# Graph network with edge messages, dense adjacency layers and graph convolutions

A Trainium2 kernel in raw Bass, and a series of changes to it. Each change is traced through the code, then its result is given.

The sync engine loads the two factors of six matrix products into `stage[m % 2]`, the Tensor engine multiplies them into banks 1 to 4, and the Scalar engine copies each product to `folded`, from which the sync engine stores it. Between these folds the edges are sorted: for each of 28 groups the Vector engine makes one-hots, the Scalar engine scales them by keys, and `place` multiplies them into banks 5 to 7, through rings of three buffers. The result becomes `slot_row`, from which Pool gathers edge rows, end points and node rows for 85 edge steps, and dense node layers and graph convolutions follow. SBUF tensors stand at fixed offsets in regions such as `pre`, `hot_at`, `late_sort` and `loop`, several of which overlay each other. Semaphores alone order the engines.

## The inputs

The reference program's inputs, by name, type and shape:

~~~text
x: float32 [625, 512]
src: int32 [20625]
dst: int32 [20625]
edge_attr_128: float32 [20625, 128]
L0_gnn_We1: float32 [128, 512]
L0_gnn_be1: float32 [512]
L0_gnn_We2: float32 [512, 512]
L0_gnn_be2: float32 [512]
L0_gnn_Wn1: float32 [512, 512]
L0_gnn_bn1: float32 [512]
L0_gnn_Wn2: float32 [512, 512]
L0_gnn_bn2: float32 [512]
L1_gnn_W_init: float32 [512, 512]
L1_gnn_W_fwd: float32 [3, 512, 512]
L1_gnn_W_bwd: float32 [3, 512, 512]
L1_gnn_W_self: float32 [3, 512, 1536]
L2_gnn_W: float32 [512, 512]
L2_gnn_b: float32 [512]
L3_gnn_W1: float32 [512, 256]
L3_gnn_b1: float32 [256]
L3_gnn_W2: float32 [256, 128]
L3_gnn_b2: float32 [128]
L3_gnn_W3: float32 [128, 128]
L3_gnn_b3: float32 [128]
L3_gnn_W4: float32 [512, 512]
L3_gnn_b4: float32 [512]
~~~

## The kernel

This version passes the check below. Parts that the changes do not touch are left out, as marked.

~~~python
from contextlib import ExitStack
import concourse.bass as bass
from concourse import mybir
F32 = mybir.dt.float32
F32R = mybir.dt.float32r
BF16 = mybir.dt.bfloat16
F16 = mybir.dt.float16
I32 = mybir.dt.int32
ALU = mybir.AluOpType
ACT = mybir.ActivationFunctionType
AX = mybir.AxisListType.X
P = 128
N = 625
C = 5
NC = N // C
NP = N + 1
HALF = (314, 312)
F = 512
K = F // P
E = 20625
R = 128
EP = 125
ET = E // EP
PAIR = 2 * P
STEPS = (E + C * (PAIR - 1)) // PAIR
TILES = 2 * STEPS
FOLDS = 6
GROUP = 6
GROUPS = (ET + GROUP - 1) // GROUP
ETP = GROUPS * GROUP
HOT_RING = 3
AFTER = (((), (0,), (1, 2), (3, 4)), ((5, 6), (7,), (8, 9), (10,)), ((11, 12), (13,), (14, 15), (16,)),
         ((17, 18), (19,), (20, 21), (22,)), ((23, 24), (25,), (26, 27), ()), ((), (), (), ()))
REGION = 256
KEY_ONE, KEY_SHIFT, KEY_P = 127 << 10, 13, 7
LAYERS = 3
W1C, W2C, W3C = 256, 128, 128
UNITS = [("aggT", 5, 5), ("mlp1", 8, 16), ("adjT", 10, 11), ("mlp2", 5, 0), ("h1T", 5, 5), ("init", 15, 10),
         ("large", 1, 0), ("degrow", 4, 0), ("layer0", 31, 26), ("layer1", 31, 26), ("layer2", 21, 16),
         ("h2T", 5, 5), ("lin2", 5, 5), ("conv2", 5, 0), ("sumrow", 2, 2), ("h3T", 5, 5), ("lin_a", 5, 5),
         ("conv_a", 4, 8), ("lin_b", 5, 5), ("conv_b", 2, 4), ("lin_c", 5, 5), ("conv_c", 2, 4), ("last", 5, 0)]
WOVEN, OUT_AT, TURN_AT = [], [0] * C, [0] * C
_at = 0
for _c in range(C + 1):
    if _c < C:
        WOVEN.append(("out", _c, _at))
        OUT_AT[_c] = _at
# ... lines 48 to 52 left out
OUT_END, WOVEN_UNITS = OUT_AT[C - 1] + 1, _at
UNIT, ACTS = {}, {}
# ... lines 55 to 58 left out
LAYER_UNITS, LAYER_ACTS = 31, 26
WEIGHT_TIMES = (0, 8)
NC_BYTES = C * F * 4
EPS = 1e-5
class Step:
    def __init__(self, reg, c):
        self.reg, self.c = reg, c
    def at(self, k):
        return Step(self.reg, self.c + k)
    @property
    def slot(self):
        return self.c % 2
    def count(self, per, add=0):
        if self.reg is None:
            return per * self.c + add
        return self.reg * (2 * per) + (per * self.c + add)
    def rounds(self, per):
        if self.reg is None:
            return per * (self.c // 2 + 1)
        return self.reg * per + per * (self.c // 2 + 1)
    def wait(self, eng, sem, per, add=0):
        if self.reg is not None or per * self.c + add > 0:
            eng.wait_ge(sem, self.count(per, add))
def steps(eng, n, body, lead=2):
    pairs = (n - 3 - lead) // 2
    for c in range(lead):
        body(Step(None, c))
    with eng.Fori(0, pairs) as i:
        body(Step(i, lead))
        body(Step(i, lead + 1))
    for c in range(lead + 2 * pairs, n):
        body(Step(None, c))
def build(nc, a, out):
    with ExitStack() as ctx:
        def sem(name):
            return ctx.enter_context(nc.semaphore(name))
        base = (nc.sbuf_base + 63) // 64 * 64
        end = nc.sbuf_usable_end
        ctx.enter_context(nc.sbuf_tensor("arena", [P, end - base - 64], mybir.dt.uint8))
        size = {F32: 4, F32R: 4, I32: 4, BF16: 2, F16: 2}
        class Region:
            def __init__(self, at):
                self.at = at
            def __call__(self, name, shape, dt):
                n = size[dt]
                for s in shape[1:]:
                    n *= s
                t = nc.alloc_sbuf_tensor_at(name, shape, dt, offset=self.at)
                self.at += (n + 31) // 32 * 32
                assert self.at <= end, (name, self.at, end)
                return t
# ... lines 110 to 162 left out
        s32 = loop("s32", [P, K, PAIR], F32)
        s_hi = [loop(f"s_hi{i}", [P, K, PAIR], F32R) for i in range(2)]
        s_lo = [loop(f"s_lo{i}", [P, K, PAIR], F32R) for i in range(2)]
        msg = [loop(f"msg{j}", [P, F], F32) for j in range(2)]
        m_hi = [loop(f"m_hi{i}", [P, 2, F], F32R) for i in range(2)]
        m_lo = [loop(f"m_lo{i}", [P, 2, F], F32R) for i in range(2)]
        oh_src = [loop(f"oh_src{i}", [P, 2, NC + 1], F32R) for i in range(2)]
        oh_srcb = [loop(f"oh_srcb{i}", [P, 2, NC + 1], BF16) for i in range(2)]
        oh_dst = [loop(f"oh_dst{i}", [P, 2, NP], BF16) for i in range(2)]
        pre = Region(main.at)
        spare = Region(w_hi_at)
        stage = [r(f"stage{i}", [P, 2, K, F], F32) for i, r in enumerate((pre, spare))]
        assert spare.at <= keep.at
        end_rows = pre("end_rows", [EP, ET, 2], I32)
        no_end = pre("no_end", [1, 2], I32)
        lo16 = pre("lo16", [EP, ETP], F16)
        hi16 = pre("hi16", [EP, ETP], F16)
        iota_lo = pre("iota_lo", [EP, P, 2], F16)
        iota_hi = pre("iota_hi", [EP, TILES, 2], F16)
        keys = pre("keys", [EP, GROUPS], I32)
        key_no = pre("key_no", [EP, GROUPS], I32)
        region_no = pre("region_no", [P, GROUP, TILES], F16)
        tile_no = pre("tile_no", [P, TILES], F32)
        counts32 = pre("counts32", [EP, C], F32)
        total_i = pre("total_i", [P, C], I32)
        chunks_i = pre("chunks_i", [P, C], I32)
        chunks_f = pre("chunks_f", [P, C], F32)
        upto = pre("upto", [P, C], F32)
        first = pre("first", [P, C], F32)
        first_tile = pre("first_tile", [P, C], F32)
        offset = pre("offset", [EP, C], F32)
        zeros5 = pre("zeros5", [P, C], F32)
        bucket_f = [pre(f"bucket_f{i}", [P, TILES], F32) for i in range(2)]
        late_sort, hot_at = Region(pre.at), Region(pre.at)
        zeros = pre("zeros", [EP, ET], F32)
        reach = pre("reach", [EP, C + 1, ET], F32)
        pos_at = Region(pre.at)
        member = pre("member", [EP, C, ET], F32)
        pos_f = pos_at("pos_f", [EP, ET], F32)
        pos_i = pos_at("pos_i", [EP, ET], I32)
        pos_lo = pos_at("pos_lo", [EP, ET], I32)
        pos_hi = pos_at("pos_hi", [EP, ET], I32)
        rank = pre("rank", [EP, C, ET], F32)
        before = pre("before", [P, P], F32)
        ones32 = pre("ones32", [P, P], F32)
        src_i = pre("src_i", [EP, ET], I32)
        dst_i = pre("dst_i", [EP, ET], I32)
        src_f = pre("src_f", [EP, ET], F32)
        hot_lo = [hot_at(f"hot_lo{i}", [EP, GROUP // 2, P, 2], F16) for i in range(HOT_RING)]
        hot_hi = [hot_at(f"hot_hi{i}", [EP, GROUP // 2, TILES, 2], F16) for i in range(HOT_RING)]
        marked = [hot_at(f"marked{i}", [EP, GROUP // 2, P, 2], F16) for i in range(HOT_RING)]
        tail_pre = Region(max(pre.at, hot_at.at, loop.at))
        folded = [tail_pre(f"folded{i}", [P, K, F], F32) for i in range(2)]
        assert tail_pre.at - 2 * K * F * 4 >= loop.at
        region_of = late_sort("region_of", [P, GROUP, TILES], F32)
        key = late_sort("key", [P, TILES], F32)
        key_p = late_sort("key_p", [P, TILES], I32)
        key_t = late_sort("key_t", [P, TILES], I32)
        number = [late_sort(f"number{i}", [P, TILES], F32) for i in range(3)]
        assert late_sort.at <= tail_pre.at - 2 * K * F * 4
        node = Region(keep.at)
        z_hi = [None, None]
        z_lo = [None, None]
        z_hi[0] = node("zf_hi", [P, K, NP], F32R)
# ... lines 227 to 255 left out
        ps = ctx.enter_context(nc.psum_tensor("ps", [P, 8, 512], F32))
        h_dram = nc.dram_tensor("h_dram", [N, F], F32, kind="Internal").ap()
        ends_dram = nc.dram_tensor("ends_dram", [E + 1, 2], I32, kind="Internal").ap()
        fold_dram = nc.dram_tensor("fold_dram", [FOLDS, P, K * F], F32, kind="Internal").ap()
        x_in, edges_in, dst_in, small_in, h_saved = sem("x_in"), sem("edges_in"), sem("dst_in"), sem("small_in"), sem("h_saved")
        late_small_in = sem("late_small_in")
        consts_ready = sem("consts_ready")
        ln_stats, ln_act, ln_coef = sem("ln_stats"), sem("ln_act"), sem("ln_coef")
        res_ready = sem("res_ready")
        edge_weights_in, node_weights_in = sem("edge_weights_in"), sem("node_weights_in")
        weights_hi, weights_lo = sem("weights_hi"), sem("weights_lo")
        stage_in = [sem(f"stage_in{i}") for i in range(2)]
        fold_mm, fold_ev = sem("fold_mm"), sem("fold_ev")
        fold_st = [sem(f"fold_st{i}") for i in range(2)]
        sort_step, rank_mm, counts_ready = sem("sort_step"), sem("rank_mm"), sem("counts_ready")
        perm_zeroed, hots_lo_made, hots_hi_made, marks_made, perm_mm = (
            sem("perm_zeroed"), sem("hots_lo_made"), sem("hots_hi_made"), sem("marks_made"), sem("perm_mm"))
        perm_out, pos_ready, keys_ready = sem("perm_out"), sem("pos_ready"), sem("keys_ready")
        ends_in = [sem(f"ends_in{i}") for i in range(2)]
        ends_packed, ends_saved = sem("ends_packed"), sem("ends_saved")
        nodes_known = sem("nodes_known")
        table_ready, picked, picks_landed = sem("table_ready"), sem("picked"), sem("picks_landed")
        ends_ready = sem("ends_ready")
        rbf_in = [sem(f"rbf_in{i}") for i in range(2)]
        xg_in = [sem(f"xg_in{i}") for i in range(2)]
# ... lines 281 to 293 left out
        WEIGHTS = ((we2_hi, we2_lo, we2_raw), (we1_hi, we1_lo, we1_raw),
# ... lines 295 to 297 left out
        def _(sp):
            sp.dma_start(src_i[:], a["src"]).then_inc(edges_in, 16)
            sp.dma_start(dst_i[:], a["dst"]).then_inc(dst_in, 16)
            def load_factors(m):
                for part, w in enumerate((a["fold_a"], a["fold_b"])):
                    sp.dma_start(stage[m % 2][:, part].rearrange("p k f -> p (k f)"), w[m]).then_inc(stage_in[m % 2], 16)
            def save_product(m):
                sp.wait_ge(fold_ev, (m + 1) * K)
                sp.dma_start(fold_dram[m], folded[m % 2][:].rearrange("p k f -> p (k f)")).then_inc(fold_st[m % 2], 16)
# ... lines 307 to 309 left out
            sp.wait_ge(ends_packed, 4)
            sp.dma_start(ends_dram[0:1], no_end[:]).then_inc(ends_saved, 16)
            sp.dma_start(ends_dram[1:].rearrange("(p t) w -> p (t w)", p=EP),
                         end_rows[:].rearrange("p t w -> p (t w)")).then_inc(ends_saved, 16)
            sp.wait_ge(fold_mm, K)
            load_factors(2)
            save_product(0)
            sp.dma_start(we2_raw[:].rearrange("p k f -> p (k f)"), a["we2"]).then_inc(edge_weights_in, 16)
            sp.dma_start(we1_raw[:], a["we1"]).then_inc(edge_weights_in, 16)
            sp.dma_start(be1[:], a["be1"]).then_inc(small_in, 16)
            sp.dma_start(row_a[:], a["be2"].to_broadcast([P, F])).then_inc(small_in, 16)
            for m in range(3, FOLDS):
                sp.wait_ge(fold_mm, K * (m - 1))
                load_factors(m)
                save_product(m - 2)
                if m == 4:
                    sp.wait_ge(ln_act, 1 + C)
                    sp.dma_start(h_dram.rearrange("(c p) f -> p c f", p=NC), h32[:]).then_inc(h_saved, 16)
            for m in range(FOLDS - 2, FOLDS):
                save_product(m)
            sp.wait_ge(fold_mm, K * FOLDS)
            for i in range(3):
                sp.dma_start(w_raw[i][:].rearrange("p k f -> p (k f)"), a["nodew"][i]).then_inc(node_weights_in, 16)
            sp.dma_start(bn1[:], a["bn1"]).then_inc(late_small_in, 16)
            sp.dma_start(conv_bias[:], a["conv_bias"]).then_inc(late_small_in, 16)
            sp.dma_start(row_b[:], a["bn2"].to_broadcast([P, F])).then_inc(late_small_in, 16)
            sp.wait_ge(flushed, 2 * STEPS)
            for i in range(2):
                sp.wait_ge(fold_st[i], 16 * FOLDS // 2)
            sources = []
            for l in range(LAYERS):
# ... lines 341 to 359 left out
        def _(pool):
            pool.memset(ones32[:], 1.0).then_inc(consts_ready, 1)
            pool.memset(zeros[:], 0.0).then_inc(consts_ready, 1)
            pool.memset(zeros5[:], 0.0).then_inc(consts_ready, 1)
# ... lines 364 to 369 left out
            pool.iota(iota_hi[:], pattern=[[1, TILES], [0, 2]], base=0, channel_multiplier=0,
                      allow_small_or_imprecise_dtypes=True).then_inc(consts_ready, 1)
            pool.iota(key_no[:], pattern=[[1 << KEY_P, GROUPS]], base=KEY_ONE, channel_multiplier=1).then_inc(consts_ready, 1)
            pool.iota(tile_no[:], pattern=[[1, TILES]], base=0, channel_multiplier=0,
                      allow_small_or_imprecise_dtypes=True).then_inc(consts_ready, 1)
# ... lines 375 to 384 left out
                      allow_small_or_imprecise_dtypes=True).then_inc(consts_ready, 1)
            pool.iota(iota_s[:], pattern=[[1, NC + 1]], base=0, channel_multiplier=0,
                      allow_small_or_imprecise_dtypes=True).then_inc(consts_ready, 1)
            pool.iota(iota_d[:], pattern=[[1, NP]], base=0, channel_multiplier=0,
                      allow_small_or_imprecise_dtypes=True).then_inc(consts_ready, 1)
            pool.wait_ge(consts_ready, 13)
            pool.affine_select(out=ident[:], in_=ident[:], compare_op=ALU.not_equal, fill=1.0,
                               base=0, pattern=[[-1, P]], channel_multiplier=1).then_inc(consts_ready, 1)
            pool.memset(ones[:].bitcast(F32), 1.0).then_inc(consts_ready, 1)
            pool.memset(acc_agg[:], 0.0).then_inc(consts_ready, 1)
            pool.memset(acc_adj[:], 0.0).then_inc(consts_ready, 1)
            pool.wait_ge(table_ready, 2)
            pool.wait_ge(fold_mm, K * (FOLDS - 1))
            pool.wait_ge(h_saved, 16)
            pool.wait_ge(ends_saved, 32)
            def pick_edges(t):
                t.wait(pool, rT_mm, 1, -1)
                t.wait(pool, ends_ready, 1, -1)
                pool.tensor_copy(edge_picks[t.slot][:], slot_row[:, bass.ds(t.count(2), 2)]).then_inc(picked, 1)
            def pick_nodes(t):
                t.wait(pool, msg_ready, 2, -2)
                pool.wait_ge(ends_in[t.slot], t.rounds(32))
                pool.sem_inc(nodes_known, 1)
                pool.tensor_copy(node_picks[t.slot][:], end_ids[t.slot][:, :, 1]).then_inc(picked, 1)
            def gather_edges(t):
                for j in range(2):
                    pool.indirect_dma_start(
                        rbf[t.slot][:, j], None, a["edge"],
                        bass.IndirectOffsetOnAxis(ap=edge_picks[t.slot][:, j, 0:1], axis=0)).then_inc(rbf_in[t.slot], 16)
                for j in range(2):
                    pool.indirect_dma_start(
                        end_ids[t.slot][:, j], None, ends_dram,
                        bass.IndirectOffsetOnAxis(ap=edge_picks[t.slot][:, j, 1:2], axis=0)).then_inc(ends_in[t.slot], 16)
            def gather_nodes(t):
                for j in range(2):
                    pool.indirect_dma_start(
                        xg[t.slot][:, j], None, h_dram,
                        bass.IndirectOffsetOnAxis(ap=node_picks[t.slot][:, j:j + 1], axis=0)).then_inc(xg_in[t.slot], 16)
# ... lines 423 to 433 left out
            def edge_step(t):
                def within(k):
                    return t.reg is not None or t.c + k < STEPS
                if within(3):
                    pick_edges(t.at(3))
                if within(1):
                    pick_nodes(t.at(1))
                    pool.wait_ge(picked, t.count(2, 6) if within(3) else t.c + STEPS + 2)
                    pool.sem_inc(picks_landed, 1)
                    gather_nodes(t.at(1))
# ... lines 444 to 455 left out
            pool.wait_ge(act_done, ACTS["adjT"] + 2 * C + 1)
            pool.tensor_tensor(adj_lo[0][:], acc3, adj_hi[0][:], op=ALU.subtract).then_inc(adj_split, 1)
            def add_loops():
                pool.wait_ge(filled, UNIT["layer2"] + 16)
# ... lines 460 to 471 left out
                for c in range(C):
                    d = slice(c * NC, c * NC + NC)
                    pool.tensor_tensor(adj_lo[0][:, c, d], diag[:, 1, c], adj_hi[0][:, c, d],
                                       op=ALU.subtract).then_inc(adj_self, 1)
            for j in range(3 * (LAYERS + 1)):
                if j == 3 * LAYERS:
# ... lines 478 to 482 left out
                pool.tensor_tensor(w_lo[j % 3][:].rearrange("p k f -> p (k f)"), wstage[:],
                                   w_hi[j % 3][:].rearrange("p k f -> p (k f)"), op=ALU.subtract).then_inc(w_split, 1)
        @block.scalar
        def _(act):
            act.wait_ge(consts_ready, 8)
            def norm(k):
                act.wait_ge(ln_stats, 2 * C * (k + 1))
                act.activation(std[:], mv[:, :, 1], ACT.Sqrt, bias=eps_col[0:NC, :]).then_inc(ln_act, 1)
                act.wait_ge(ln_coef, 2 * (k + 1))
                for c in range(C):
                    act.activation(h32[:, c], x_res[:, c], ACT.Relu, bias=shift[:, c:c + 1],
                                   scale=rstd[:, c:c + 1]).then_inc(ln_act, 1)
            def weights_high(start, end):
                for i in range(start, end):
                    if i < 2:
                        act.wait_ge(edge_weights_in, 32)
                    else:
                        act.wait_ge(node_weights_in, 48)
                    act.activation(WEIGHTS[i][0][:], WEIGHTS[i][2][:], ACT.Copy).then_inc(weights_hi, 1)
            def mark(i):
                act.wait_ge(keys_ready, 1)
                act.wait_ge(hots_lo_made, i + 1)
                act.activation(marked[i % HOT_RING][:], hot_lo[i % HOT_RING][:], ACT.Copy,
                               scale=keys[:, i:i + 1].bitcast(F32)).then_inc(marks_made, 1)
            def product_out(m, u):
                if u == 0 and m >= 2:
                    act.wait_ge(fold_st[m % 2], 16 * (m // 2))
                act.wait_ge(fold_mm, m * K + u + 1)
                act.activation(folded[m % 2][:, u], ps[:, 1 + u], ACT.Copy).then_inc(fold_ev, 1)
            for m in range(FOLDS):
                for u in range(K):
                    for i in AFTER[m][u]:
                        mark(i)
                    if (m, u) == (2, 1):
                        norm(0)
                    if (m, u) == (3, 1):
                        weights_high(0, 2)
                    product_out(m, u)
            def rows_hi(t):
                s = t.slot
                act.wait_ge(rT_mm, t.count(1, 1))
                t.wait(act, z1_mm, 2, -2)
                act.activation(rT_hi[s][:], ps[:, 0, 0:PAIR], ACT.Copy).then_inc(rT_hi_ready, 1)
            def silu(t):
                s = t.slot
                t.wait(act, s_lo_ready, 1)
# ... lines 529 to 534 left out
                t.wait(act, feat_mm, 2, -2)
                act.activation(s_hi[s][:], s32[:], ACT.Copy).then_inc(s_hi_ready, 1)
            def message_hi(t, j):
                s = t.slot
                act.wait_ge(msg_ready, t.count(2, j + 1))
                t.wait(act, scat_mm, 2, -2)
                act.activation(m_hi[s][:, j], msg[j][:], ACT.Copy).then_inc(m_hi_ready, 1)
            def seed(j):
                act.activation(ps[:, 3 + j], row_a[:], ACT.Copy).then_inc(seeded, 1)
            def widen_hots(t):
                s = t.slot
                act.wait_ge(hots_ready, t.count(3, 1))
                t.wait(act, scat_mm, 2, -2)
                act.activation(oh_src[s][:], oh_srcb[s][:], ACT.Copy).then_inc(oh_src_ready, 1)
            act.wait_ge(small_in, 32)
            act.wait_ge(fold_ev, K * FOLDS)
            seed(0)
            seed(1)
# ... lines 553 to 570 left out
            steps(act, STEPS, edge_step)
            def copy_units(stage_name, n, view, func=ACT.Copy):
                for i in range(n):
                    act.wait_ge(filled, UNIT[stage_name] + i + 1)
                    dst, src = view(i)
                    act.activation(dst, src, func).then_inc(act_done, 1)
            def bank(u):
                return ps[:, u % 8]
            def turned(stage_name):
                return lambda c: (ht_hi[:, :, c * NC:c * NC + NC],
                                  bank(UNIT[stage_name] + c)[:, 0:K * NC].rearrange("p (k n) -> p k n", k=K))
# ... lines 582 to 584 left out
            for i in range(2 * K):
# ... lines 586 to 592 left out
                act.wait_ge(act_done, ACTS["mlp1"] + 2 * i + 1)
                act.activation(s1_hi[:, g, cols], z32[:, i % 2, 0:w], ACT.Copy).then_inc(act_done, 1)
            def adjT_hi(i):
                j, part = i // 2, i % 2
                cols = slice(0, 4 * NC) if part == 0 else slice(4 * NC, N)
                w = 4 * NC if part == 0 else NC
                return adj_hi[1][:, j, cols], bank(UNIT["adjT"] + i)[0:NC, 0:w]
            copy_units("adjT", 2 * C, adjT_hi)
            act.activation(adj_hi[0][:], acc3, ACT.Copy).then_inc(act_done, 1)
            norm(1)
            copy_units("h1T", C, turned("h1T"))
            def out_and_turned(count, bank_of):
                for what, c, at in WOVEN:
# ... lines 606 to 609 left out
                    else:
                        act.activation(ht_hi[:, :, c * NC:c * NC + NC],
                                       b[:, 0:K * NC].rearrange("p (k n) -> p k n", k=K),
                                       ACT.Copy).then_inc(act_done, 1)
            out_and_turned(lambda n: UNIT["init"] + n, lambda n: bank(UNIT["init"] + n))
            def weight_high(slot, j):
                act.wait_ge(wstage_in, 16 * j + 16)
                act.activation(w_hi[slot][:].rearrange("p k f -> p (k f)"), wstage[:], ACT.Copy).then_inc(w_split, 1)
            def layer(l, last):
                def count(n):
                    return l * LAYER_UNITS + (UNIT["layer0"] + n)
                for i in range(16):
# ... lines 622 to 626 left out
                    act.wait_ge(freed, count(i + 1))
                    act.activation(z_hi[d][:, f, cols], z32[:, i % 2, 0:w], ACT.Copy).then_inc(act_done, 1)
                weight_high(2, l * 3 + 2)
                if last:
# ... lines 631 to 641 left out
            for c in range(C):
                act.wait_ge(freed, UNIT["lin2"] + c + 1)
                act.activation(h_hi[:, c], g32[:, c], ACT.Copy, scale=dinv_col[:, 0, c:c + 1]).then_inc(act_done, 1)
            weight_high(1, 3 * LAYERS + 1)
            for half in range(2):
# ... lines 647 to 652 left out
            def conv(name, lin, f0, chunks):
# ... lines 654 to 658 left out
                for i in range(2 * chunks):
# ... lines 660 to 667 left out
                    act.wait_ge(act_done, ACTS[name] + 2 * i + 1)
                    act.activation(ht_hi[:, f, cols], relu32[:, i % 2, 0:w], ACT.Copy).then_inc(act_done, 1)
            conv("conv_a", "lin_a", 0, 2)
            conv("conv_b", "lin_b", 2, 1)
            conv("conv_c", "lin_c", 3, 1)
        @block.tensor
        def _(pe):
            def three(outp, left, right, start, stop):
                (lh, ll), (rh, rl) = left, right
                pe.matmul(outp, lh, rh, start=start, stop=False)
                pe.matmul(outp, lh, rl, start=False, stop=False)
                return pe.matmul(outp, ll, rh, start=False, stop=stop)
            def onto(outp, left, right):
                (lh, ll), (rh, rl) = left, right
                pe.matmul(outp, lh, rh, start=False, stop=False, skip_group_check=True)
                pe.matmul(outp, lh, rl, start=False, stop=False, skip_group_check=True)
                return pe.matmul(outp, ll, rh, start=False, stop=False, skip_group_check=True)
            def by_exact(outp, left, right, start, stop):
                (lh, ll), (rh, _) = left, right
                pe.matmul(outp, lh, rh, start=start, stop=False)
                return pe.matmul(outp, ll, rh, start=False, stop=stop)
            def exact_by(outp, left, right, start, stop):
                (lh, _), (rh, rl) = left, right
                pe.matmul(outp, lh, rh, start=start, stop=False)
                return pe.matmul(outp, lh, rl, start=False, stop=stop)
            pe.wait_ge(consts_ready, 5)
            pe.wait_ge(counts_ready, 1)
            pe.matmul(ps[0:EP, 0, 0:C], before[0:EP, 0:EP], counts32[:], start=True, stop=True).then_inc(rank_mm, 1)
            pe.matmul(ps[:, 0, 8:8 + C], ones32[0:EP, :], counts32[:], start=True, stop=True).then_inc(rank_mm, 1)
            def place(i):
                pe.wait_ge(hots_hi_made, i + 1)
                pe.wait_ge(marks_made, i + 1)
                r = i % HOT_RING
                for j in range(min(GROUP, ET - i * GROUP)):
                    mm = pe.matmul(ps[:, 5 + j // 2, j % 2 * REGION:j % 2 * REGION + TILES],
                                   marked[r][:, j // 2, :, j % 2], hot_hi[r][:, j // 2, :, j % 2],
                                   start=False, stop=False, skip_group_check=True)
                mm.then_inc(perm_mm, 1)
            def fold(m, u):
                f = slice(u * P, u * P + P)
                pe.wait_ge(stage_in[m % 2], 32 * (m // 2 + 1))
                if m > 0:
                    pe.wait_ge(fold_ev, (m - 1) * K + u + 1)
                for k in range(K):
                    mm = pe.matmul(ps[:, 1 + u], stage[m % 2][:, 0, k, f], stage[m % 2][:, 1, k],
                                   start=k == 0, stop=k == K - 1)
                mm.then_inc(fold_mm, 1)
            pe.wait_ge(perm_zeroed, 1)
            for m in range(FOLDS):
                for u in range(K):
                    fold(m, u)
                    for i in AFTER[m][u]:
                        place(i)
            def turn_rows(t):
                s = t.slot
                pe.wait_ge(rbf_in[s], t.rounds(32))
                t.wait(pe, rT_lo_ready, 1)
                pe.transpose(ps[:, 0, 0:P], rbf[s][:, 0], ident[:])
                pe.transpose(ps[:, 0, P:PAIR], rbf[s][:, 1], ident[:]).then_inc(rT_mm, 1)
# ... lines 727 to 737 left out
            def second_layer(t, j):
                s = t.slot
                e = slice(j * P, j * P + P)
                pe.wait_ge(s_hi_ready, t.count(1, 1))
                pe.wait_ge(s_lo_ready, t.count(1, 1))
                pe.wait_ge(seeded, t.count(2, j + 1))
                for k in range(K):
                    mm = onto(ps[:, 3 + j], (s_hi[s][:, k, e], s_lo[s][:, k, e]), (we2_hi[:, k], we2_lo[:, k]))
                mm.then_inc(feat_mm, 1)
# ... lines 747 to 765 left out
            turn_rows(Step(None, 0))
            pe.wait_ge(fold_ev, K * FOLDS)
            pe.wait_ge(weights_hi, 2)
            pe.wait_ge(weights_lo, 2)
            first_layer(Step(None, 0))
            turn_rows(Step(None, 1))
            def edge_step(t):
                if t.reg is not None or t.c + 1 < STEPS:
                    first_layer(t.at(1))
                second_layer(t, 0)
                if t.reg is not None or t.c + 2 < STEPS:
                    turn_rows(t.at(2))
                second_layer(t, 1)
                if t.reg is not None or t.c > 0:
                    scatter(t.at(-1))
            steps(pe, STEPS, edge_step)
            scatter(Step(None, STEPS - 1))
            def unit(u):
                if u >= 8:
                    pe.wait_ge(freed, u - 7)
                return ps[:, u % 8]
            def turn(stage_name, src, ready, *need):
                for c in range(C):
                    pe.wait_ge(ready, need[0] + c if len(need) == 1 else need[0])
                    b = unit(UNIT[stage_name] + c)
                    for k in range(K):
                        mm = pe.transpose(b[:, k * NC:k * NC + NC], src(c, k), ident[0:NC, 0:NC])
                    mm.then_inc(filled, 1)
            def halves(i):
                w = HALF[i % 2]
                return slice((i % 2) * HALF[0], (i % 2) * HALF[0] + w), w
            def ht(k, c):
                n = slice(c * NC, c * NC + NC)
                return ht_hi[:, k, n], ht_lo[:, k, n]
# ... lines 800 to 811 left out
            def after_turn(stage_name):
                return lambda c: (ACTS[stage_name] + c + 1, UNIT[stage_name] + c + 1)
# ... lines 814 to 859 left out
            def init_chunk(c, b):
                pe.wait_ge(act_done, ACTS["h1T"] + c + 1)
                pe.wait_ge(freed, UNIT["h1T"] + c + 1)
                for k in range(K):
                    mm = three(b[0:NC], ht(k, c), (w_hi[2][:, k], w_lo[2][:, k]), k == 0, k == K - 1)
                return mm
# ... lines 866 to 878 left out
                def count(n):
                    return l * LAYER_UNITS + (UNIT["layer0"] + n)
                def layer_unit(n):
                    pe.wait_ge(freed, count(n - 6 if n < 8 else n - 7))
                    return ps[:, n % 8]
# ... lines 884 to 966 left out
            def after_conv(name, chunks):
                return lambda c: (ACTS[name] + 2 * (2 * chunks - (c < 2)), UNIT[name] + 2 * chunks - (c < 2))
# ... lines 969 to 977 left out
        def _(dve):
            def bank(u):
                return ps[:, u % 8]
            def row_stats(c):
                dve.bn_stats(stats[:, c], x_res[:, c]).then_inc(ln_stats, 1)
            def norm(k):
                dve.wait_ge(ln_stats, 2 * C * k + C)
                for c in range(C):
                    dve.bn_aggr(mv[:, c], stats[:, c]).then_inc(ln_stats, 1)
                dve.wait_ge(ln_act, (1 + C) * k + 1)
                dve.reciprocal(rstd[:], std[:]).then_inc(ln_coef, 1)
                dve.wait_ge(ln_coef, 2 * k + 1)
                dve.scalar_tensor_tensor(out=shift[:], in0=mv[:, :, 0], scalar=-1.0, in1=rstd[:],
                                         op0=ALU.mult, op1=ALU.mult).then_inc(ln_coef, 1)
            chain = [0]
            def link(ins):
                chain[0] += 1
                ins.then_inc(sort_step, 1)
                dve.wait_ge(sort_step, chain[0])
# ... lines 997 to 1010 left out
            dve.wait_ge(rows_part, 2 * C + 3)
            dve.tensor_copy(counts32[:], rank[:, :, ET - 1]).then_inc(counts_ready, 1)
            dve.wait_ge(rank_mm, 2)
            link(dve.tensor_scalar(total_i[:], ps[:, 0, 8:8 + C], float(PAIR - 1), None, ALU.add))
# ... lines 1015 to 1026 left out
            link(dve.tensor_scalar(pos_i[:], pos_f[:], -1.0, None, ALU.add))
            dve.tensor_scalar(pos_lo[:], pos_i[:], P - 1, None, ALU.bitwise_and).then_inc(rows_part, 1)
            dve.tensor_scalar(pos_hi[:], pos_i[:], P.bit_length() - 1, None, ALU.logical_shift_right).then_inc(rows_part, 1)
            dve.wait_ge(rows_part, 3 * C + 4)
            dve.tensor_copy(lo16[:, 0:ET], pos_lo[:]).then_inc(pos_ready, 1)
            dve.wait_ge(rows_part, 3 * C + 5)
            dve.tensor_copy(hi16[:, 0:ET], pos_hi[:]).then_inc(pos_ready, 1)
            dve.wait_ge(consts_ready, 8)
            dve.tensor_scalar(keys[:], key_no[:], KEY_SHIFT, None, ALU.logical_shift_left).then_inc(keys_ready, 1)
            def hots(i):
                r = i % HOT_RING
                if i >= HOT_RING:
                    dve.wait_ge(perm_mm, i - HOT_RING + 1)
                else:
                    dve.wait_ge(pos_ready, 2)
                    dve.wait_ge(ends_packed, 4)
                for at, hot, iota, w, made in ((lo16, hot_lo, iota_lo, P, hots_lo_made),
                                               (hi16, hot_hi, iota_hi, TILES, hots_hi_made)):
                    pair = at[:, i * GROUP:i * GROUP + GROUP].rearrange("p (j u) -> p j u", u=2)
                    dve.tensor_tensor(hot[r][:], iota[:, None].to_broadcast([EP, GROUP // 2, w, 2]),
                                      pair[:, :, None].to_broadcast([EP, GROUP // 2, w, 2]),
                                      op=ALU.is_equal).then_inc(made, 1)
            def weights_low(start, end):
                for i in range(start, end):
                    high, low, raw = WEIGHTS[i]
                    dve.wait_ge(weights_hi, i + 1)
                    dve.tensor_tensor(low[:], raw[:], high[:], op=ALU.subtract).then_inc(weights_lo, 1)
            def bucket_tables():
                dve.wait_ge(consts_ready, 9)
                link(dve.tensor_scalar(first_tile[:], first[:], 2.0, None, ALU.mult))
                link(dve.tensor_scalar(bucket_f[0][:], tile_no[:], first_tile[:, 1:2], None, ALU.is_ge))
                for b in range(2, C):
                    link(dve.scalar_tensor_tensor(out=bucket_f[(b + 1) % 2][:], in0=tile_no[:], scalar=first_tile[:, b:b + 1],
                                                  in1=bucket_f[b % 2][:], op0=ALU.is_ge, op1=ALU.add))
                link(dve.memset(base2[:, :, 1], 0.0))
                link(dve.tensor_scalar(base2[:, :, 0], bucket_f[C % 2][:], float(NC), None, ALU.mult))
                link(dve.tensor_copy(bucket_row[:], bucket_f[C % 2][0:1, 0:TILES:2]))
            for m in range(FOLDS):
                for u in range(K):
                    for i in AFTER[m][u]:
                        hots(i)
                    if (m, u) == (1, 3):
                        dve.wait_ge(x_in, 16)
                        for c in range(C):
                            row_stats(c)
                    if (m, u) == (2, 1):
                        norm(0)
                    if (m, u) == (3, 1):
                        weights_low(0, 2)
                    if (m, u) == (4, 1):
                        bucket_tables()
            dve.wait_ge(perm_mm, GROUPS)
            dve.wait_ge(consts_ready, 11)
            found = ps[:, 5:8].rearrange("p b (h w) -> p (b h) w", w=REGION)[:, :, 0:TILES]
# ... lines 1081 to 1097 left out
            for part in range(2):
                dve.tensor_scalar(slot_row[:, :, part], number[2][:], float(part - GROUP * (KEY_ONE >> KEY_P)), 0.0,
                                  ALU.add, ALU.max).then_inc(table_ready, 1)
            dve.wait_ge(consts_ready, 17)
            def rows_lo(t):
                s = t.slot
                dve.wait_ge(rT_hi_ready, t.count(1, 1))
                dve.tensor_tensor(rT_lo[s][:], ps[:, 0, 0:PAIR], rT_hi[s][:], op=ALU.subtract).then_inc(rT_lo_ready, 1)
            def edge_ends(t):
                s = t.slot
                dve.wait_ge(ends_in[s], t.rounds(32))
                t.wait(dve, hots_ready, 3, -3)
                dve.tensor_tensor(ends[s][:], end_ids[s][:], base2[:, bass.ds(t.count(2), 2)],
                                  op=ALU.subtract).then_inc(ends_ready, 1)
            def silu_lo(t):
                s = t.slot
                dve.wait_ge(s_hi_ready, t.count(1, 1))
                t.wait(dve, feat_mm, 2, -2)
                dve.tensor_tensor(s_lo[s][:], s32[:], s_hi[s][:], op=ALU.subtract).then_inc(s_lo_ready, 1)
            def message(t, j):
                s = t.slot
                dve.wait_ge(feat_mm, t.count(2, j + 1))
                dve.wait_ge(xg_in[s], t.rounds(32))
                t.wait(dve, m_lo_ready, 2, j - 1)
                dve.tensor_tensor(msg[j][:], ps[:, 3 + j], xg[s][:, j], op=ALU.mult).then_inc(msg_ready, 1)
            def message_lo(t, j):
                s = t.slot
                dve.wait_ge(m_hi_ready, t.count(2, j + 1))
                dve.tensor_tensor(m_lo[s][:, j], msg[j][:], m_hi[s][:, j], op=ALU.subtract).then_inc(m_lo_ready, 1)
            def one_hots(t):
                s = t.slot
# ... lines 1129 to 1173 left out
            def halves(i):
                w = HALF[i % 2]
                return slice((i % 2) * HALF[0], (i % 2) * HALF[0] + w), w
            def turned_lo(name):
                for c in range(C):
                    n = slice(c * NC, c * NC + NC)
                    dve.wait_ge(act_done, ACTS[name] + c + 1)
                    dve.tensor_tensor(ht_lo[:, :, n],
                                      bank(UNIT[name] + c)[:, 0:K * NC].rearrange("p (k n) -> p k n", k=K),
                                      ht_hi[:, :, n], op=ALU.subtract).then_inc(freed, 1)
            turned_lo("aggT")
            for i in range(2 * K):
                cols, w = halves(i)
                dve.wait_ge(act_done, ACTS["mlp1"] + 2 * i + 2)
                dve.tensor_tensor(s1_lo[:, i // 2, cols], z32[:, i % 2, 0:w], s1_hi[:, i // 2, cols],
                                  op=ALU.subtract).then_inc(freed, 1)
            for i in range(2 * C):
                cols = slice(0, 4 * NC) if i % 2 == 0 else slice(4 * NC, N)
                w = 4 * NC if i % 2 == 0 else NC
                dve.wait_ge(act_done, ACTS["adjT"] + i + 1)
                dve.tensor_tensor(adj_lo[1][:, i // 2, cols], bank(UNIT["adjT"] + i)[0:NC, 0:w],
                                  adj_hi[1][:, i // 2, cols], op=ALU.subtract).then_inc(freed, 1)
            dve.tensor_reduce(part_col[:, 0], acc3, axis=AX, op=ALU.add).then_inc(deg_step, 1)
            for c in range(C):
# ... lines 1198 to 1203 left out
            turned_lo("h1T")
            dve.tensor_reduce(peaks[:], acc3, axis=AX, op=ALU.max).then_inc(peak_step, 1)
            dve.wait_ge(peak_step, 1)
            dve.tensor_reduce(peak[:], peaks[:], axis=AX, op=ALU.max).then_inc(peak_step, 1)
            dve.wait_ge(peak_step, 2)
            dve.tensor_scalar(large[:], peak[:].to_broadcast([NC, 2]), 4095.0, None, ALU.is_gt).then_inc(peak_step, 1)
            def out_and_turned(count, bank_of, acts):
                for i, (what, c, at) in enumerate(WOVEN):
                    if what == "out":
                        dve.wait_ge(act_done, acts(i + 1))
                        dve.scalar_tensor_tensor(out=h_lo[:, c], in0=bank_of(at)[0:NC], scalar=0.0, in1=h_hi[:, c],
                                                 op0=ALU.max, op1=ALU.subtract).then_inc(freed, 1)
                    else:
                        dve.wait_ge(filled, count(at + 2))
# ... lines 1218 to 1235 left out
                def count(n):
                    return l * LAYER_UNITS + (UNIT["layer0"] + n)
                def acts(n):
                    return l * LAYER_ACTS + (ACTS["layer0"] + n)
# ... lines 1240 to 1248 left out
                def low(i):
                    cols, w = halves(i)
                    d, f = i // 8, i % 8 // 2
                    dve.wait_ge(act_done, acts(i + 1))
                    dve.tensor_tensor(z_lo[d][:, f, cols], z32[:, i % 2, 0:w], z_hi[d][:, f, cols],
                                      op=ALU.subtract).then_inc(z_lo_ready, 1)
# ... lines 1255 to 1341 left out
def kernel(**inputs):
# ... lines 1343 to 1345 left out
    def packed(w):
        return w.reshape(-1, P, w.shape[1]).transpose(1, 0, 2).reshape(P, -1)
# ... lines 1348 to 1372 left out
    for name, v in data.items():
        v = np.ascontiguousarray(v)
        arrays[f"in_{name}"] = v
        args[name] = nc.dram_tensor(f"in_{name}", v.shape, mybir.dt.from_np(v.dtype), kind="ExternalInput").ap()
    out = nc.dram_tensor("out_0", (N, F), F32, kind="ExternalOutput").ap()
# ... lines 1378 to 1381 left out
~~~

## The check

Each version is built for the chip and then run in the instruction-level simulator with its race detector on. The run must end, and the outputs must be finite and agree with the reference within bounds. A version can fail by a data race (a PSUM bank conflict among them), a semaphore race, a deadlock, NaN or inf, wrong values, a read of memory that it has not written, or a refusal by the build. The simulator fills memory that was never written with NaN and refuses most reads of bytes that still belong to an earlier tile.

## Change 1, to the kernel above

~~~diff
--- before.py
+++ after.py
@@ -183,6 +183,8 @@
         key_no = pre("key_no", [EP, GROUPS], I32)
         region_no = pre("region_no", [P, GROUP, TILES], F16)
         tile_no = pre("tile_no", [P, TILES], F32)
+        before = pre("before", [P, P], F32)
+        ones32 = pre("ones32", [P, P], F32)
         counts32 = pre("counts32", [EP, C], F32)
         total_i = pre("total_i", [P, C], I32)
         chunks_i = pre("chunks_i", [P, C], I32)
@@ -196,18 +198,15 @@
         late_sort, hot_at = Region(pre.at), Region(pre.at)
         zeros = pre("zeros", [EP, ET], F32)
         reach = pre("reach", [EP, C + 1, ET], F32)
-        pos_at = Region(pre.at)
         member = pre("member", [EP, C, ET], F32)
-        pos_f = pos_at("pos_f", [EP, ET], F32)
-        pos_i = pos_at("pos_i", [EP, ET], I32)
-        pos_lo = pos_at("pos_lo", [EP, ET], I32)
-        pos_hi = pos_at("pos_hi", [EP, ET], I32)
         rank = pre("rank", [EP, C, ET], F32)
-        before = pre("before", [P, P], F32)
-        ones32 = pre("ones32", [P, P], F32)
+        pos_f = pre("pos_f", [EP, ET], F32)
         src_i = pre("src_i", [EP, ET], I32)
         dst_i = pre("dst_i", [EP, ET], I32)
         src_f = pre("src_f", [EP, ET], F32)
+        pos_i = pre("pos_i", [EP, ET], I32)
+        pos_lo = pre("pos_lo", [EP, ET], I32)
+        pos_hi = pre("pos_hi", [EP, ET], I32)
         hot_lo = [hot_at(f"hot_lo{i}", [EP, GROUP // 2, P, 2], F16) for i in range(HOT_RING)]
         hot_hi = [hot_at(f"hot_hi{i}", [EP, GROUP // 2, TILES, 2], F16) for i in range(HOT_RING)]
         marked = [hot_at(f"marked{i}", [EP, GROUP // 2, P, 2], F16) for i in range(HOT_RING)]
~~~

The change places `before` and `ones32` ahead of the start of `late_sort` and `hot_at`, and gives `pos_f`, `pos_i`, `pos_lo` and `pos_hi` space of their own in `pre` in place of sharing `member`'s. Two things are to be checked: whether the last reads of `pos_lo` and `pos_hi` precede any write through `hot_at`, and whether `folded` and `late_sort` fit the resulting layout.

The last reads of `pos_lo` and `pos_hi` are the two `dve.tensor_copy` calls into `lo16` and `hi16`, and each adds one to `pos_ready` on completion. Counted in bytes from the start of `hot_at`, `pos_f` now lies at 11,296, `pos_i` at 13,984, `pos_lo` at 14,656 and `pos_hi` at 15,328. The `marked` ring, at 10,752 to 15,360, covers them wholly or in part. `mark(i)` waits for `hots_lo_made` at `i + 1`, and `hots(0)` raises that only after `dve.wait_ge(pos_ready, 2)` and `dve.wait_ge(ends_packed, 4)`. Every write through `hot_at` therefore follows both copies. `zeros`, `reach`, `member` and `rank` keep their offsets from that start.

From the same start `late_sort` ends at 8,320, `hot_at` at 15,360 and `pre` at 16,000. `tail_pre` begins at the largest of `pre.at`, `hot_at.at` and `loop.at`, so `folded` shares no byte with the three regions, and both asserts on `tail_pre.at` hold. `before` and `ones32` now lie below the start of `hot_at`, where neither overlay reaches them.

Verdict: it passes the check.

Result: the version passed the check.

## Change 2, to the kernel above

This one passes the check and is taken as given; a later change starts from it.

~~~diff
--- before.py
+++ after.py
@@ -172,6 +172,8 @@
         pre = Region(main.at)
         spare = Region(w_hi_at)
         stage = [r(f"stage{i}", [P, 2, K, F], F32) for i, r in enumerate((pre, spare))]
+        fold_hi = [r(f"fold_hi{i}", [P, 2, K, F], F32R) for i, r in enumerate((pre, spare))]
+        fold_lo = [r(f"fold_lo{i}", [P, 2, K, F], F32R) for i, r in enumerate((pre, spare))]
         assert spare.at <= keep.at
         end_rows = pre("end_rows", [EP, ET, 2], I32)
         no_end = pre("no_end", [1, 2], I32)
@@ -211,7 +213,7 @@
         hot_lo = [hot_at(f"hot_lo{i}", [EP, GROUP // 2, P, 2], F16) for i in range(HOT_RING)]
         hot_hi = [hot_at(f"hot_hi{i}", [EP, GROUP // 2, TILES, 2], F16) for i in range(HOT_RING)]
         marked = [hot_at(f"marked{i}", [EP, GROUP // 2, P, 2], F16) for i in range(HOT_RING)]
-        tail_pre = Region(max(pre.at, hot_at.at, loop.at))
+        tail_pre = Region(max(pre.at, hot_at.at))
         folded = [tail_pre(f"folded{i}", [P, K, F], F32) for i in range(2)]
         assert tail_pre.at - 2 * K * F * 4 >= loop.at
         region_of = late_sort("region_of", [P, GROUP, TILES], F32)
@@ -265,6 +267,7 @@
         edge_weights_in, node_weights_in = sem("edge_weights_in"), sem("node_weights_in")
         weights_hi, weights_lo = sem("weights_hi"), sem("weights_lo")
         stage_in = [sem(f"stage_in{i}") for i in range(2)]
+        split_hi, split_lo = sem("split_hi"), sem("split_lo")
         fold_mm, fold_ev = sem("fold_mm"), sem("fold_ev")
         fold_st = [sem(f"fold_st{i}") for i in range(2)]
         sort_step, rank_mm, counts_ready = sem("sort_step"), sem("rank_mm"), sem("counts_ready")
@@ -319,7 +322,7 @@
             sp.dma_start(be1[:], a["be1"]).then_inc(small_in, 16)
             sp.dma_start(row_a[:], a["be2"].to_broadcast([P, F])).then_inc(small_in, 16)
             for m in range(3, FOLDS):
-                sp.wait_ge(fold_mm, K * (m - 1))
+                sp.wait_ge(split_lo, K * (m - 2))
                 load_factors(m)
                 save_product(m - 2)
                 if m == 4:
@@ -394,7 +397,6 @@
             pool.memset(acc_agg[:], 0.0).then_inc(consts_ready, 1)
             pool.memset(acc_adj[:], 0.0).then_inc(consts_ready, 1)
             pool.wait_ge(table_ready, 2)
-            pool.wait_ge(fold_mm, K * (FOLDS - 1))
             pool.wait_ge(h_saved, 16)
             pool.wait_ge(ends_saved, 32)
             def pick_edges(t):
@@ -499,6 +501,11 @@
                     else:
                         act.wait_ge(node_weights_in, 48)
                     act.activation(WEIGHTS[i][0][:], WEIGHTS[i][2][:], ACT.Copy).then_inc(weights_hi, 1)
+            def factor_high(m, k):
+                act.wait_ge(stage_in[m % 2], 32 * (m // 2 + 1))
+                if m > 2:
+                    act.wait_ge(fold_mm, K * (m - 1))
+                act.activation(fold_hi[m % 2][:, :, k], stage[m % 2][:, :, k], ACT.Copy).then_inc(split_hi, 1)
             def mark(i):
                 act.wait_ge(keys_ready, 1)
                 act.wait_ge(hots_lo_made, i + 1)
@@ -513,6 +520,8 @@
                 for u in range(K):
                     for i in AFTER[m][u]:
                         mark(i)
+                    if m + 1 < FOLDS:
+                        factor_high(m + 1, u)
                     if (m, u) == (2, 1):
                         norm(0)
                     if (m, u) == (3, 1):
@@ -705,12 +714,19 @@
                 mm.then_inc(perm_mm, 1)
             def fold(m, u):
                 f = slice(u * P, u * P + P)
-                pe.wait_ge(stage_in[m % 2], 32 * (m // 2 + 1))
-                if m > 0:
+                if m == 0:
+                    pe.wait_ge(stage_in[0], 32)
+                else:
                     pe.wait_ge(fold_ev, (m - 1) * K + u + 1)
                 for k in range(K):
-                    mm = pe.matmul(ps[:, 1 + u], stage[m % 2][:, 0, k, f], stage[m % 2][:, 1, k],
-                                   start=k == 0, stop=k == K - 1)
+                    if m == 0:
+                        mm = pe.matmul(ps[:, 1 + u], stage[0][:, 0, k, f], stage[0][:, 1, k], start=k == 0, stop=k == K - 1)
+                        continue
+                    if u == 0:
+                        pe.wait_ge(split_lo, (m - 1) * K + k + 1)
+                    hi, lo = fold_hi[m % 2], fold_lo[m % 2]
+                    mm = three(ps[:, 1 + u], (hi[:, 0, k, f], lo[:, 0, k, f]), (hi[:, 1, k], lo[:, 1, k]),
+                               k == 0, k == K - 1)
                 mm.then_inc(fold_mm, 1)
             pe.wait_ge(perm_zeroed, 1)
             for m in range(FOLDS):
@@ -1046,6 +1062,10 @@
                     dve.tensor_tensor(hot[r][:], iota[:, None].to_broadcast([EP, GROUP // 2, w, 2]),
                                       pair[:, :, None].to_broadcast([EP, GROUP // 2, w, 2]),
                                       op=ALU.is_equal).then_inc(made, 1)
+            def factor_low(m, k):
+                dve.wait_ge(split_hi, (m - 1) * K + k + 1)
+                dve.tensor_tensor(fold_lo[m % 2][:, :, k], stage[m % 2][:, :, k], fold_hi[m % 2][:, :, k],
+                                  op=ALU.subtract).then_inc(split_lo, 1)
             def weights_low(start, end):
                 for i in range(start, end):
                     high, low, raw = WEIGHTS[i]
@@ -1065,6 +1085,8 @@
                 for u in range(K):
                     for i in AFTER[m][u]:
                         hots(i)
+                    if m + 1 < FOLDS:
+                        factor_low(m + 1, u)
                     if (m, u) == (1, 3):
                         dve.wait_ge(x_in, 16)
                         for c in range(C):
~~~

## Change 3, on top of change 2

~~~diff
--- before.py
+++ after.py
@@ -397,6 +397,7 @@
             pool.memset(acc_agg[:], 0.0).then_inc(consts_ready, 1)
             pool.memset(acc_adj[:], 0.0).then_inc(consts_ready, 1)
             pool.wait_ge(table_ready, 2)
+            pool.wait_ge(fold_mm, K * (FOLDS - 1))
             pool.wait_ge(h_saved, 16)
             pool.wait_ge(ends_saved, 32)
             def pick_edges(t):
~~~

The change adds a Pool wait for `fold_mm` at `K * (FOLDS - 1)` between the waits on `table_ready` and `h_saved`. Two things are to be checked: whether `fold_mm` reaches that count without anything Pool does after the wait, and whether Pool's later writes into loop buffers stay clear of what the last fold reads.

`table_ready` is raised on the Vector engine after `dve.wait_ge(perm_mm, GROUPS)`, with `GROUPS` at 28. `place(27)` gives the 28th increment, and `AFTER[4][2]` puts it behind `fold(4, 2)`. Matmuls complete in program order, as the Trainium skill's TensorE page states, so `fold_mm` is at least 19 once Pool passes `table_ready`. The new wait asks for 20, and only `fold(4, 3)` can be missing. It has one wait, `fold_ev` at 16, because `stage_in` is waited for in fold 0 alone and `split_lo` is waited for at `u == 0` alone. `product_out(3, 3)` gives that increment, and the Scalar engine issues it before `mark(27)`, for which `place(27)` has already waited. Nothing of Pool's is needed.

After the wait Pool writes `edge_picks` and `node_picks` and gathers into `rbf`, `end_ids` and `xg`. The diff moves no buffer and removes no wait, so every order that it allows was allowed in the passing version it starts from. Count 20 also ends all reads of `fold_hi[0]` and `fold_lo[0]`. Fold 5 reads `fold_hi[1]` and `fold_lo[1]`, which lie in `spare`.

Verdict: it passes the check.

Result: the version passed the check.

## Change 4, to the kernel above

~~~diff
--- before.py
+++ after.py
@@ -25,6 +25,7 @@
 STEPS = (E + C * (PAIR - 1)) // PAIR
 TILES = 2 * STEPS
 FOLDS = 6
+ER = R + 2
 GROUP = 6
 GROUPS = (ET + GROUP - 1) // GROUP
 ETP = GROUPS * GROUP
@@ -32,7 +33,7 @@
 AFTER = (((), (0,), (1, 2), (3, 4)), ((5, 6), (7,), (8, 9), (10,)), ((11, 12), (13,), (14, 15), (16,)),
          ((17, 18), (19,), (20, 21), (22,)), ((23, 24), (25,), (26, 27), ()), ((), (), (), ()))
 REGION = 256
-KEY_ONE, KEY_SHIFT, KEY_P = 127 << 10, 13, 7
+KEY_ONE, KEY_SHIFT, KEY_P = 127 << 23, 13, 7
 LAYERS = 3
 W1C, W2C, W3C = 256, 128, 128
 UNITS = [("aggT", 5, 5), ("mlp1", 8, 16), ("adjT", 10, 11), ("mlp2", 5, 0), ("h1T", 5, 5), ("init", 15, 10),
~~~

The change adds a constant `ER` and sets `KEY_ONE` to `127 << 23` in place of `127 << 10`. Two things are to be checked: whether `key_no` shifted left by `KEY_SHIFT` gives 32-bit patterns in `keys` that are the fp32 scales `mark` needs, and whether the offset `GROUP * (KEY_ONE >> KEY_P)` subtracted for `slot_row` matches what `number[2]` holds.

`key_no` holds `KEY_ONE` plus `p + 128 * i`, and the second part is at most 124 + 3,456 = 3,580. The Trainium skill's page on DVE scalar operands and raw-bit mode states that logical shifts act on the raw 32-bit lane. `127 << 23` fills bits 23 to 29, and `KEY_SHIFT` moves them to bits 36 to 42, out of the word. `keys` keeps `(p + 128 * i) << 13`, whose fp32 exponent field is 0 to 3, so each scale in `mark` is below 2^-123. `marked` is F16, with a smallest positive value of 2^-24, so it is all zeros. `place` then adds only zeros to banks 5 to 7, and `found` tells no edge from another.

The subtracted offset becomes 6 * (127 << 16) = 49,938,432. `number[2]` is F32, with a spacing of 4 at that size, so it cannot hold consecutive edge numbers there, and anything below is clamped to 0 by `ALU.max`. `gather_edges` uses `slot_row` as row numbers into `a["edge"]` and `ends_dram`. The edges miss their slots, and the output has wrong values.

Verdict: it gives wrong values.

Result: the version gave wrong values.

~~~text
output 0 (625, 512): relative error 3.495e-01 (under 2e-2 is asked for); farthest at (281, 390): 8.020439147949219 for 4.319038391113281
~~~
